# A change to a kernel

A Trainium2 kernel in Tile. Each change is traced through the code before it is run; then its result is given, and at the end why.

## The inputs

The reference program's inputs, by name, type and shape:

~~~text
x: float32 [1, 4096, 512]
ctx_1024: float32 [1, 3202, 512]
itok_BxS2_4_31999: int32 [1, 3202]
ctxb_2048x64: float32 [1, 3202, 64]
L0_xattn_A: float32 [64, 64]
L0_xattn_Bmat: float32 [512, 64]
L0_xattn_Cmat: float32 [64, 512]
L0_xattn_W_in: float32 [512, 512]
L0_xattn_b_in: float32 [512]
L0_xattn_W_qkv: float32 [1536, 512]
L0_xattn_b_qkv: float32 [1536]
L0_xattn_W_o: float32 [512, 512]
L0_xattn_b_o: float32 [512]
L0_xattn_W_prog: float32 [512, 64]
L0_xattn_b_prog: float32 [512]
L0_xattn_g1: float32 [512]
L0_xattn_beta1: float32 [512]
L0_xattn_g2: float32 [512]
L0_xattn_beta2: float32 [512]
~~~

## The kernel

This version passes the check below.

~~~python
from contextlib import ExitStack
import concourse.bass as bass
import concourse.tile as tile
from concourse import mybir
from concourse.masks import make_identity
from concourse._compat import with_exitstack
F32 = mybir.dt.float32
BF16 = mybir.dt.bfloat16
I32 = mybir.dt.int32
AF = mybir.ActivationFunctionType
ALU = mybir.AluOpType
AX = mybir.AxisListType
PSUM = bass.MemoryType.PSUM
DRAM = bass.MemoryType.DRAM
T, S2, H, NH, HD, NS = 4096, 3202, 512, 8, 64, 64
P = 128
NC = H // P
NCH = 26
CK = 124
NDC = NCH // 2
GC = 4
QB = 512
NQB = T // QB
NT = QB // P
QU = QB // 2
LAG = 3
EPS = 1e-5
L = 16
LT = 8
PRE = 2 * LT
NCK = T // L // 2
TOL = 2.0**-21
def keys(c):
    return CK if c < GC else CK - 1
def key0(c):
    return c * (CK - 1) + min(c, GC)
@with_exitstack
def xattn_ssm_kernel(
    ctx: ExitStack,
    tc: tile.TileContext,
    x: bass.AP,
    ctx_in: bass.AP,
    ctxb: bass.AP,
    at: bass.AP,
    bmat: bass.AP,
    cmat: bass.AP,
    w_in: bass.AP,
    b_in: bass.AP,
    wqkv_t: bass.AP,
    b_qkv: bass.AP,
    wo_t: bass.AP,
    b_o: bass.AP,
    wprog_t: bass.AP,
    b_prog: bass.AP,
    g1: bass.AP,
    beta1: bass.AP,
    g2: bass.AP,
    beta2: bass.AP,
    out: bass.AP,
):
    nc = tc.nc
    dram = ctx.enter_context(tc.tile_pool(name="dram", bufs=1, space=DRAM))
    x1d = dram.tile([T, H], F32, name="x1d")
    kd = dram.tile([NC, NDC, P, 2 * CK], F32, name="kd")
    vd = dram.tile([NC, NDC, CK, 2, P], F32, name="vd")
    const = ctx.enter_context(tc.tile_pool(name="const", bufs=1))
    u = const.tile([P, L, NCK], F32, name="u")
    END = NCK - QU // L
    nc.gpsimd.memset(u[NS:, :, END:], 0.0)
    ident = const.tile([P, P], F32, name="ident")
    make_identity(nc, ident)
    zeros = const.tile([P, H], BF16, name="zeros")
    nc.gpsimd.memset(zeros, 0.0)
    ones = const.tile([P, HD], F32, name="ones")
    nc.vector.memset(ones, 1.0)
    neg_half = const.tile([P, 1], F32, name="neg_half")
    nc.gpsimd.memset(neg_half, -0.5)
    g1s = const.tile([P, NC], F32, name="g1s")
    be1s = const.tile([P, NC], F32, name="be1s")
    g2s = const.tile([P, NC], F32, name="g2s")
    be2s = const.tile([P, NC], F32, name="be2s")
    bqkv = const.tile([P, 3 * NC], F32, name="bqkv")
    wc = const.tile([P, NC, NS], F32, name="wc")
    bu = const.tile([P, 1], F32, name="bu")
    rowb = const.tile([P, H], F32, name="rowb")
    modb = const.tile([P, H], F32, name="modb")
    a_t = const.tile([P, P], F32, name="a_t")
    nc.vector.memset(a_t, 0.0)
    actx = ctx.enter_context(ExitStack())
    kv = actx.enter_context(tc.tile_pool(name="kv", bufs=1))
    wq = kv.tile([P, NC, H], F32, name="wq")
    wo = kv.tile([P, NC, H], F32, name="wo")
    ln = actx.enter_context(tc.tile_pool(name="ln", bufs=2))
    def normalize(xt, n, name, later=False, pool=None):
        pool = pool or ln
        st = pool.tile([P, nc.vector.BN_STATS_DIM], F32, tag="st", name=f"st_{name}")
        nc.vector.bn_stats(st[:n], xt[:n])
        mv = pool.tile([P, nc.vector.BN_AGGR_DIM], F32, tag="mv", name=f"mv_{name}")
        nc.vector.bn_aggr(mv[:n], st[:n])
        ve = pool.tile([P, 1], F32, tag="ve", name=f"ve_{name}")
        nc.gpsimd.tensor_scalar(ve[:n], mv[:n, 1:2], EPS, None, ALU.add)
        rstd = pool.tile([P, 1], F32, tag="rstd", name=f"rstd_{name}")
        nc.gpsimd.tensor_tensor(rstd[:n], ve[:n], neg_half[:n], ALU.pow)
        nmr = pool.tile([P, 1], F32, tag="nmr", name=f"nmr_{name}")
        nc.gpsimd.tensor_scalar(
            nmr[:n], mv[:n, 0:1], rstd[:n], -1.0, ALU.mult, ALU.mult
        )
        def scaled():
            xh = pool.tile([P, H], F32, tag="xh", name=f"xh_{name}")
            nc.scalar.activation(
                xh[:n], xt[:n], AF.Identity, bias=nmr[:n], scale=rstd[:n]
            )
            return xh
        return scaled if later else scaled()
    def transposes(pool, tag, xh, n, name):
        tp = pool.tile([P, NC, P], F32, tag=tag, name=f"tp_{name}")
        for c in range(NC):
            nc.tensor.transpose(
                tp[:, c, :n], xh[:n, c * P : (c + 1) * P], ident[:n, :n]
            )
        return tp[:, :, :n]
    xp_ = actx.enter_context(tc.tile_pool(name="xp", bufs=2))
    xnp = actx.enter_context(tc.tile_pool(name="xnp", bufs=2))
    qp = actx.enter_context(tc.tile_pool(name="qp", bufs=6))
    ps_m = actx.enter_context(tc.tile_pool(name="ps_m", bufs=2, space=PSUM))
    qt = {}
    def queries(Q, fetched=None):
        xns = []
        for half in range(2):
            xn = xnp.tile([P, NC, QU], F32, tag="xn", name=f"xn_{Q}_{half}")
            xns.append(xn)
            for t in range(NT // 2):
                r = Q * QB + half * QU + t * P
                if fetched:
                    xt = fetched[:, half * (NT // 2) + t, :]
                else:
                    xt = xp_.tile([P, H], F32, tag="x", name=f"x_{r}", bufs=3)
                    nc.sync.dma_start(xt, x[r : r + P, :])
                    yield False
                scaled = normalize(xt, P, f"x{r}", later=True)
                yield False
                yield False
                xh = scaled()
                yield False
                tp = transposes(ps_m, "m", xh, P, f"x{r}")
                yield True
                nc.scalar.copy(xn[:, :, t * P : (t + 1) * P], tp)
                yield False
                yield False
        for hp in range(NC):
            pq = ps_m.tile([P, 512], F32, tag="m", name=f"pq_{Q}_{hp}")
            for half in range(2):
                for i in range(NC):
                    nc.tensor.matmul(
                        pq[:, half * QU : (half + 1) * QU],
                        wq[:, i, hp * P : (hp + 1) * P],
                        xns[half][:, i, :],
                        start=(i == 0),
                        stop=(i == NC - 1),
                    )
            yield True
            t = qp.tile([P, QB], F32, tag="q", name=f"q_{Q}_{hp}")
            nc.scalar.activation(
                t, pq, AF.Identity, bias=bias[:, hp : hp + 1], scale=HD**-0.5
            )
            qt[Q, hp] = t
            yield False
    prep = ExitStack()
    kps = prep.enter_context(tc.tile_pool(name="kps", bufs=2, space=PSUM))
    wp = prep.enter_context(tc.tile_pool(name="wkv", bufs=1))
    cin = prep.enter_context(tc.tile_pool(name="cin", bufs=3))
    ctp = prep.enter_context(tc.tile_pool(name="cT", bufs=2))
    wsrc = wqkv_t.rearrange("(c p) o -> p c o", p=P)
    bias = const.tile([P, 3 * NC], F32, name="bias")
    wk = wp.tile([P, NC, H], F32, name="wk")
    wv = wp.tile([P, NC, H], F32, name="wv")
    raw = [wp.tile([P, NC, H], F32, name=f"raw_{k}") for k in "qkv"]
    def fetch_w(k, queue, part=slice(0, NC)):
        queue.dma_start(raw[k][:, part], wsrc[:, part, k * H : (k + 1) * H])
    def gain(k, w):
        for i in range(NC):
            nc.vector.tensor_scalar(
                w[:, i, :], raw[k][:, i, :], g1s[:, i : i + 1], None, ALU.mult
            )
    def shift(k):
        pr = ps_m.tile([P, 512], F32, tag="m", name=f"pr_{k}")
        for i in range(NC):
            nc.tensor.matmul(
                pr[0:1, :], be1s[:, i : i + 1], raw[k][:, i, :],
                start=(i == 0), stop=(i == NC - 1),
            )
        yield
        row = wp.tile([1, H], F32, name=f"shift_{k}")
        nc.vector.tensor_copy(row, pr[0:1, :])
        yield
        pb = ps_m.tile([P, 512], F32, tag="m", name=f"pb_{k}")
        for o in range(NC):
            nc.tensor.matmul(
                pb[:, o : o + 1], row[:, o * P : (o + 1) * P], ones[0:1, 0:1],
                start=True, stop=True,
            )
        yield
        nc.vector.tensor_tensor(
            bias[:, k * NC : (k + 1) * NC],
            pb[:, :NC],
            bqkv[:, k * NC : (k + 1) * NC],
            ALU.add,
        )
        yield
    def side():
        fetch_w(0, nc.scalar)
        yield from shift(2)
        win = wp.tile([P, NC, H], F32, name="win")
        nc.scalar.dma_start(win, w_in.rearrange("(c p) i -> p c i", p=P))
        bm = wp.tile([P, NC, NS], F32, name="bm")
        nc.scalar.dma_start(bm, bmat.rearrange("(c p) s -> p c s", p=P))
        bi = wp.tile([P, NC], F32, name="bi")
        nc.scalar.dma_start(bi, b_in)
        gain(0, wq)
        yield from shift(0)
        cb = wp.tile([P, S2 // P, NS], F32, name="cb")
        a = S2 // P * P
        nc.scalar.dma_start(cb, ctxb[:a, :].rearrange("(p c) d -> p c d", p=P))
        cb2 = wp.tile([S2 - a, NS], F32, name="cb2")
        nc.scalar.dma_start(cb2, ctxb[a:, :])
        x0 = wp.tile([P, NT, H], F32, name="x0")
        yield
        nc.vector.tensor_scalar(bias[:, :NC], bias[:, :NC], HD**-0.5, None, ALU.mult)
        nc.scalar.dma_start(rowb, b_o.rearrange("(a h) -> a h", a=1).to_broadcast([P, H]))
        nc.scalar.dma_start(modb, b_prog.to_broadcast([P, H]))
        wp_t = wp.tile([NS, H], F32, name="wp_t")
        nc.scalar.dma_start(wp_t, wprog_t)
        for k in (0, NS):
            nc.scalar.dma_start(a_t[k : k + NS, k : k + NS], at)
        yield
        nc.scalar.dma_start(wo, wo_t.rearrange("(c p) o -> p c o", p=P))
        pw = ps_m.tile([P, 512], F32, tag="m", name="pw")
        for c in range(NC):
            nc.tensor.matmul(
                pw[:NS, :], bm[:, c, :], win[:, c, :], start=(c == 0), stop=(c == NC - 1)
            )
        yield
        wct = wp.tile([NS, H], F32, name="wct")
        nc.vector.tensor_copy(wct, pw[:NS, :])
        yield
        pt = ps_m.tile([P, NC, P], F32, tag="m", name="pt")
        for i in range(NC):
            nc.tensor.transpose(
                pt[:, i, :NS], wct[:, i * P : (i + 1) * P], ident[:NS, :NS]
            )
        yield
        wcr = wp.tile([P, NC, NS], F32, name="wcr")
        nc.vector.tensor_copy(wcr, pt[:, :, :NS])
        for i in range(NC):
            nc.vector.tensor_scalar(
                wc[:, i, :], wcr[:, i, :], g2s[:, i : i + 1], None, ALU.mult
            )
        yield
        pb = ps_m.tile([P, 512], F32, tag="m", name="pb")
        for c in range(NC):
            nc.tensor.matmul(
                pb[:NS, 0:1], bm[:, c, :], bi[:, c : c + 1], start=(c == 0), stop=False
            )
        for i in range(NC):
            nc.tensor.matmul(
                pb[:NS, 0:1], wcr[:, i, :], be2s[:, i : i + 1], start=False, stop=(i == NC - 1)
            )
        yield
        for k in (0, NS):
            nc.vector.tensor_copy(bu[k : k + NS], pb[:NS, 0:1])
        sums = wp.tile([P, NS], F32, name="sums")
        nc.vector.tensor_reduce(sums, cb.rearrange("p c d -> p d c"), AX.X, ALU.add)
        nc.scalar.dma_start(x0, x[:QB, :].rearrange("(t p) h -> p t h", p=P))
        yield
        pm = ps_m.tile([P, 512], F32, tag="m", name="pm")
        for i, t in enumerate((sums, cb2)):
            n = t.shape[0]
            nc.tensor.matmul(
                pm[:NS, 0:1], t, ones[:n, 0:1], start=(i == 0), stop=(i == 1)
            )
        yield
        nc.vector.tensor_scalar(a_t, a_t, 0.5, None, ALU.mult)
        mean = wp.tile([NS, 1], F32, name="mean")
        nc.vector.tensor_scalar(mean, pm[:NS, 0:1], 1.0 / S2, None, ALU.mult)
        yield
        for dst, terms in (
            (modb, [(mean, wp_t)]),
            (rowb, [(bias[:, 2 * NC + c : 2 * NC + c + 1], wo[:, c, :]) for c in range(NC)]),
        ):
            pr = ps_m.tile([P, 512], F32, tag="m", name="pr")
            for i, (left, right) in enumerate(terms):
                nc.tensor.matmul(
                    pr, left.to_broadcast([left.shape[0], P]), right,
                    start=(i == 0), stop=(i == len(terms) - 1),
                )
            yield
            nc.vector.tensor_tensor(dst, pr, dst, ALU.add)
            yield
        yield from queries(0, x0)
    cxs, xhs, cts = {}, {}, {}
    def load_chunk(c):
        if c < NCH:
            n = keys(c)
            xt = cin.tile([CK, H], F32, tag="cx", name=f"cx_{c}", bufs=8)
            nc.sync.dma_start(xt[:n], ctx_in[key0(c) : key0(c) + n, :])
            cxs[c] = xt
    def norm_chunk(c):
        if c < NCH:
            xhs[c] = normalize(cxs.pop(c), keys(c), f"c{c}", pool=cin)
    def turn_chunk(c):
        if c < NCH:
            g, n = c // GC, keys(c)
            if c % GC == 0:
                cts[g] = ctp.tile([P, NC, GC * CK], F32, tag="ct", name=f"ct_{g}")
            o = key0(c) - key0(g * GC)
            copy = nc.vector.tensor_copy if c % 2 else nc.scalar.copy
            copy(cts[g][:, :, o : o + n], transposes(kps, "t", xhs.pop(c), n, f"c{c}"))
    with tc.manual_schedule():
        load_chunk(0)
        nc.scalar.dma_start(g1s, g1)
        fetch_w(2, nc.scalar, slice(0, NC // 2))
        fetch_w(2, nc.sync, slice(NC // 2, NC))
        load_chunk(1)
        load_chunk(2)
        fetch_w(1, nc.scalar)
        load_chunk(3)
        for t, src in ((be1s, beta1), (bqkv, b_qkv), (g2s, g2), (be2s, beta2)):
            nc.sync.dma_start(t, src)
        for c in range(4, 7):
            load_chunk(c)
        norm_chunk(0)
        turn_chunk(0)
        gain(2, wv)
        norm_chunk(1)
        turn_chunk(1)
        norm_chunk(2)
        work = side()
        first = shift(1)
        for c in range(NCH):
            load_chunk(c + 7)
            norm_chunk(c + 3)
            g, n = c // GC, keys(c)
            ct, o = cts[g], key0(c) - key0(g * GC)
            pv = kps.tile([P, 512], F32, tag="v", name=f"pv_{c}")
            for i in range(NC):
                nc.tensor.matmul(
                    pv[:n, :H],
                    ct[:, i, o : o + n],
                    wv[:, i, :],
                    start=(i == 0),
                    stop=(i == NC - 1),
                )
            turn_chunk(c + 2)
            vs = cin.tile([CK, NC, P], F32, tag="vs", name=f"vs_{c}")
            nc.scalar.copy(vs[:n], pv[:n, :H])
            nc.sync.dma_start(
                vd[:, c // 2, :n, c % 2, :].rearrange("h p d -> p h d"), vs[:n]
            )
            if c < GC:
                if c == 1:
                    gain(1, wk)
                for _ in range((0, 1, 1, 2)[c]):
                    next(first)
            else:
                next(work, None)
            if c % GC < GC - 1 and c < NCH - 1:
                continue
            n_g = o + n
            for hp in range(NC):
                pk = kps.tile([P, 512], F32, tag="k", name=f"pk_{g}_{hp}")
                for i in range(NC):
                    nc.tensor.matmul(
                        pk[:, :n_g],
                        wk[:, i, hp * P : (hp + 1) * P],
                        ct[:, i, :n_g],
                        start=(i == 0),
                        stop=(i == NC - 1),
                    )
                ks = cin.tile([P, GC * CK], F32, tag="ks", name=f"ks_{g}_{hp}")
                nc.scalar.activation(
                    ks[:, :n_g], pk[:, :n_g], AF.Identity, bias=bias[:, NC + hp : NC + hp + 1]
                )
                for b in range(g * GC, c + 1, 2):
                    m, k = 2 * keys(b), key0(b) - key0(g * GC)
                    nc.sync.dma_start(kd[hp, b // 2, :, :m], ks[:, k : k + m])
                for _ in range(2 if g > 1 else 1):
                    next(work, None)
        left = sum(1 for _ in work)
        assert left == 0, left
    prep.close()
    lctx = ctx.enter_context(ExitStack())
    ps_s = lctx.enter_context(tc.tile_pool(name="ps_s", bufs=2, space=PSUM))
    ps_b = lctx.enter_context(tc.tile_pool(name="ps_b", bufs=1, space=PSUM))
    ps_o = lctx.enter_context(tc.tile_pool(name="ps_o", bufs=1, space=PSUM))
    accp = actx.enter_context(tc.tile_pool(name="accp", bufs=2))
    op = actx.enter_context(tc.tile_pool(name="op", bufs=6))
    small = actx.enter_context(tc.tile_pool(name="small", bufs=2))
    kp = lctx.enter_context(tc.tile_pool(name="kp", bufs=NDC))
    sp_ = lctx.enter_context(tc.tile_pool(name="sp_", bufs=NDC + LAG + 4))
    o_t = {}
    def scores(w, c):
        n, q = keys(2 * c), w["q"]
        s = ps_s.tile([P, 2, 2, QU], F32, tag="s", name=f"s_{w['name']}_{c}")
        for b in range(2):
            for a in range(2):
                r = slice(a * HD, (a + 1) * HD)
                nc.tensor.matmul(
                    s[:n, a, b, :],
                    kts[(*w["at"][:2], c)][r, b * n : (b + 1) * n],
                    q[r],
                    start=True,
                    stop=True,
                )
        t = sp_.tile([CK, 2, 2, QU], F32, tag="s", name=f"p_{w['name']}_{c}")
        w["s"][c] = t
        w["ps"] = s
        nc.scalar.copy(t[:n], s[:n])
    def running(w, c):
        n, s = keys(2 * c), w["ps"]
        if c == 0:
            w["top"] = w["s"][0]
            return
        before = w["top"]
        if c == 1:
            w["top"] = accp.tile([CK, 2, 2, QU], F32, tag="top", name=f"top_{w['name']}")
        nc.vector.tensor_tensor(w["top"][:n], s[:n], before[:n], ALU.max)
    def maximum(w):
        m = small.tile([P, 2, 2], F32, tag="m", name=f"m_{w['name']}")
        tps = []
        for t in range(2):
            tp = ps_m.tile([P, 2, 2, CK], F32, tag="m", name=f"tt_{w['name']}_{t}")
            tps.append(tp)
            for a in range(2):
                for b in range(2):
                    nc.tensor.transpose(
                        tp[:, a, b, :],
                        w["top"][:, a, b, t * P : (t + 1) * P],
                        ident[:CK, :CK],
                    )
        yield
        for t in range(2):
            nc.vector.tensor_reduce(
                m[:, t, :], tps[t].rearrange("p a b k -> p a (b k)"), AX.X, ALU.max
            )
        yield
        mb = ps_b.tile([P, 2, QU], F32, tag="b", name=f"mb_{w['name']}")
        w["mb"] = mb
        for t in range(2):
            for a in range(2):
                nc.tensor.transpose(
                    mb[:CK, a, t * P : (t + 1) * P],
                    m[:, t, a : a + 1].to_broadcast([P, CK]),
                    ident,
                )
    def subtract(w, c):
        n, t = keys(2 * c), w["s"][c]
        nc.vector.tensor_tensor(
            t[:n],
            t[:n],
            w["mb"][:n].unsqueeze(2).to_broadcast([n, 2, 2, QU]),
            ALU.subtract,
        )
    def weights(w, c):
        n, t = keys(2 * c), w["s"][c]
        nc.scalar.activation(t[:n], t[:n], AF.Exp)
        if w["last"] and c in PE_SUMS:
            return
        before = w.get("acc")
        if before is None:
            w["acc"] = t
            return
        if c == 1:
            w["acc"] = accp.tile([CK, 2, 2, QU], F32, tag="acc", name=f"acc_{w['name']}")
        nc.gpsimd.tensor_tensor(w["acc"][:n], t[:n], before[:n], ALU.add)
    def product(w, c):
        n, t = keys(2 * c), w["s"].pop(c)
        if c == 0:
            w["po"] = ps_o.tile([P, 2, QU], F32, tag="o", name=f"po_{w['name']}")
        for b in range(2):
            for a in range(2):
                nc.tensor.matmul(
                    w["po"][a * HD : (a + 1) * HD, 0, :],
                    vts[(*w["at"][:2], c)][:n, b, a * HD : (a + 1) * HD],
                    t[:n, a, b, :],
                    start=(c == 0 and b == 0),
                    stop=(c == NDC - 1 and b == 1),
                )
        if w["last"] and c in PE_SUMS:
            if c == PE_SUMS[0]:
                w["pd"] = ps_m.tile([P, 512], F32, tag="m", name=f"pd_{w['name']}")
            sums(w["pd"], t, n, c == PE_SUMS[0], False)
    def sums(pd, t, n, start, stop):
        for b in range(2):
            for a in range(2):
                nc.tensor.matmul(
                    pd[a * HD : (a + 1) * HD, :QU],
                    ones[:n],
                    t[:n, a, b, :],
                    start=(start and b == 0),
                    stop=(stop and b == 1),
                )
    def finish_last(w):
        Q, hp, half = w["at"]
        o = op.tile([P, QU], F32, tag="o", name=f"o_{Q}_{hp}_{half}", bufs=12)
        o_t[Q, hp, half] = o
        nc.scalar.copy(o, w["po"][:, 0, :])
        sums(w["pd"], w["acc"], CK, False, True)
        yield
        rd = op.tile([P, QU], F32, tag="rd", name="rd_last", bufs=1)
        for t in range(2):
            nc.vector.reciprocal(
                rd[:, t * P : (t + 1) * P], w["pd"][:, t * P : (t + 1) * P]
            )
            if t == 0:
                yield
        nc.vector.tensor_tensor(o, o, rd, ALU.mult)
        yield
    def finish(w):
        Q, hp, half = w["at"]
        name = w["name"]
        o = op.tile([P, QU], F32, tag="o", name=f"o_{Q}_{hp}_{half}", bufs=12)
        o_t[Q, hp, half] = o
        nc.scalar.copy(o, w["po"][:, 0, :])
        acc = w["acc"]
        both = accp.tile([CK, 2, QU], F32, tag="both", name=f"both_{name}", bufs=1)
        nc.gpsimd.tensor_tensor(both, acc[:, :, 0, :], acc[:, :, 1, :], ALU.add)
        yield False
        yield False
        pd = ps_m.tile([P, 2, 2, CK], F32, tag="m", name=f"pd_{name}")
        for t in range(2):
            for a in range(2):
                nc.tensor.transpose(
                    pd[:, t, a, :], both[:, a, t * P : (t + 1) * P], ident[:CK, :CK]
                )
        yield True
        rd = small.tile([P, 2, 2], F32, tag="rd", name=f"rd_{name}")
        nc.vector.tensor_reduce(rd, pd, AX.X, ALU.add)
        nc.vector.reciprocal(rd, rd)
        wide = op.tile([P, 2, 2, HD], F32, tag="rd", name=f"wide_{name}", bufs=1)
        nc.scalar.copy(wide, rd.unsqueeze(3).to_broadcast([P, 2, 2, HD]))
        yield False
        yield False
        rb = ps_m.tile([P, 512], F32, tag="m", name=f"rb_{name}")
        for t in range(2):
            nc.tensor.transpose(
                rb[:, t * P : (t + 1) * P],
                wide[:, t].rearrange("p a d -> p (a d)"),
                ident,
            )
        yield True
        nc.vector.tensor_tensor(o, o, rb[:, :QU], ALU.mult)
        yield False
    def project(Q, tiles=range(NT), wait=0):
        for _ in range(wait):
            yield False
        for t in tiles:
            r = Q * QB + t * P
            xt = xp_.tile([P, H], F32, tag="x", name=f"xr_{r}", bufs=3)
            nc.sync.dma_start(xt, x[r : r + P, :])
            yield False
            nc.gpsimd.tensor_tensor(xt, xt, rowb, ALU.add)
            pa = ps_m.tile([P, H], F32, tag="m", name=f"pa_{r}")
            for c in range(NC):
                nc.tensor.matmul(
                    pa,
                    o_t[Q, c, t // 2][:, t % 2 * P : (t % 2 + 1) * P],
                    wo[:, c, :],
                    start=(c == 0),
                    stop=(c == NC - 1),
                )
            yield True
            x1 = xp_.tile([P, H], F32, tag="x1", name=f"x1_{r}")
            nc.vector.tensor_tensor(x1, pa, xt, ALU.add)
            scaled = normalize(x1, P, f"y{r}", later=True)
            nc.gpsimd.tensor_tensor(xt, x1, modb, ALU.add)
            yield False
            yield False
            yield False
            xh = scaled()
            yield False
            nc.sync.dma_start(x1d[r : r + P, :], xt)
            tp = transposes(ps_m, "m", xh, P, f"y{r}")
            yield True
            xn = xp_.tile([P, NC, P], F32, tag="xn2", name=f"xn2_{r}", bufs=1)
            nc.scalar.copy(xn, tp)
            yield False
            yield False
            half, c0 = divmod(r // L, NCK)
            hs = slice(half * NS, (half + 1) * NS)
            pu = ps_m.tile([P, P], F32, tag="m", name=f"pu_{r}")
            for c in range(NC):
                nc.tensor.matmul(
                    pu[hs], wc[:, c, :], xn[:, c, :], start=(c == 0), stop=(c == NC - 1)
                )
            yield True
            nc.vector.tensor_scalar(
                u[hs, :, c0 : c0 + P // L].rearrange("s j c -> s c j"),
                pu[hs].rearrange("s (c j) -> s c j", j=L),
                bu[hs],
                2.0,
                ALU.add,
                ALU.mult,
            )
            yield False
    kts, vts = {}, {}
    def load_k(i, c):
        Q, hp, half = units[i]
        if half == 0 or Q == NQB - 1:
            t = kp.tile([P, 2 * CK], F32, tag="k", name=f"k_{Q}_{hp}_{half}_{c}")
            n = 2 * keys(2 * c)
            nc.sync.dma_start(t[:, :n], kd[hp, c, :, :n])
            kts[Q, hp, c] = t
    def load_v(i, c):
        Q, hp, half = units[i]
        if half == 0 or Q == NQB - 1:
            t = kp.tile([CK, 2, P], F32, tag="v", name=f"v_{Q}_{hp}_{half}_{c}")
            n = keys(2 * c)
            nc.sync.dma_start(t[:n], vd[hp, c, :n])
            vts[Q, hp, c] = t
    units = [(Q, hp, half) for Q in range(NQB - 1) for hp in range(NC) for half in range(2)]
    units += [(NQB - 1, hp, half) for half in range(2) for hp in range(NC)]
    steps = [(i, c) for i in range(len(units)) for c in range(NDC)]
    AHEAD, AHEAD_V = 4, 9
    PE_SUMS = range(2, NDC, 2)
    ws, first, rest = {}, [], []
    held = {}
    def at(k):
        if 0 <= k < len(steps):
            return ws[steps[k][0]], steps[k][1]
    def background(more=True):
        for k, g in enumerate((first, rest)):
            for again in range(2):
                if not g or not (more or held.get(k)):
                    break
                was = held.get(k)
                held[k] = next(g[0], None)
                if held[k] is None:
                    g.pop(0)
                    continue
                if not was:
                    break
    x1r = x1d.rearrange("(v c j) o -> v j c o", v=2, j=L)
    outr = out.rearrange("(v c j) o -> v j c o", v=2, j=L)
    counts = (NCK, END)
    sv, rows, xl = {}, {}, []
    LAST = T - QU
    def fetch(j):
        if j not in rows:
            rows[j] = sp_.tile([P, 2, H], F32, tag="s", name=f"row_{j}")
        for v, n in enumerate(counts):
            nc.sync.dma_start(rows[j][:n, v, :], x1r[v, j, :n])
    def last_fetch():
        for g in range(2):
            r = LAST + g * P
            t = xp_.tile([P, H], F32, tag="x", name=f"xr_{r}", bufs=3)
            nc.sync.dma_start(t, x[r : r + P, :])
            xl.append(t)
        t = qp.tile([P, QB], F32, tag="q", name="c2")
        for k in (0, NS):
            nc.sync.dma_start(t[k : k + NS], cmat)
        sv["c2"] = t
        one = sp_.tile([P, 8, NCK], F32, tag="s", name="scan_1")
        sv["th"] = [one[:, i, :] for i in range(2)]
        sv["h"] = [one[:, 2 + i, :] for i in range(3)]
        sv["s"] = [one[:, 5 + i, :] for i in range(2)]
        sv["ok"] = one[:, 7, :]
        two = sp_.tile([P, 1024], F32, tag="s", name="scan_2")
        at_ = 0
        for name, n in (
            ("end0", NCK + 1), ("end1", NCK + 1), ("ul", PRE + 1 + P), ("hw", P), ("hl", P),
            ("sl", P + 1), ("df", NCK), ("thl", P // LT), ("st", P // LT),
            ("top", 1), ("bad", 1), ("badl", 1),
        ):
            sv[name] = two[:, at_ : at_ + n]
            at_ += n
        assert at_ <= 1024
        for g in range(2):
            nc.gpsimd.tensor_tensor(xl[g], xl[g], rowb, ALU.add)
    def terms(q, start):
        z = sv["z"][:, q % 2]
        if q:
            nc.tensor.matmul(z, a_t, u[:, 4 * q - 1 : 4 * q + 3, :], start=True, stop=True)
            return
        if start is not None:
            nc.tensor.matmul(z[:, 0, :], a_t, start, start=True, stop=True)
        nc.tensor.matmul(
            z[:, 1:, :], a_t, u[:, :3, :], start=start is None, stop=True,
            skip_group_check=True,
        )
    def sweep(start, end, fill=0):
        before = None
        for j in range(L):
            if j == 0:
                terms(0, start)
            h = sv["h"][j % 3]
            z = sv["z"][:, j // 4 % 2, j % 4, :]
            if before is not None:
                nc.tensor.matmul(z, a_t, before, start=False, stop=True, skip_group_check=True)
            if j % 4 == 1 and j + 4 < L:
                terms(j // 4 + 1, None)
            elif fill:
                for _ in range(fill):
                    nc.tensor.matmul(
                        sv["fill"], zeros[:, :P], zeros, start=True, stop=True
                    )
            if j == 0 and start is None:
                nc.vector.memset(h, 0.0)
            else:
                th = sv["th"][j % 2]
                nc.scalar.activation(th, z, AF.Tanh, scale=0.5)
                nc.vector.scalar_tensor_tensor(h, th, 1.0, z, ALU.add, ALU.mult)
            before = h
            if j < L - 1:
                yield j, h
        nc.vector.tensor_tensor(end[:, 1:], h, u[:, L - 1, :], ALU.add)
        nc.vector.tensor_copy(end[NS:, 0:1], end[:NS, NCK : NCK + 1])
        yield j, h
    def states(j, h):
        s = sv["s"][j % 2]
        nc.gpsimd.tensor_tensor(s, h, u[:, j, :], ALU.add)
        return s
    def products(j, s):
        for v, n in enumerate(counts):
            r = slice(v * NS, (v + 1) * NS)
            nc.tensor.matmul(sv["py"][j % 2][v], s[r, :], sv["c2"][r], start=True, stop=True)
    def outputs(j):
        py, t, y = sv["py"][j % 2], rows[j], sv["y"][:, j % 2, :]
        n = counts[1]
        if j % 3 < 2:
            nc.scalar.activation(y, py[1], AF.Copy, scale=0.5)
            nc.gpsimd.tensor_tensor(t[:n, 1, :], y[:n], t[:n, 1, :], ALU.add)
        for v in range(1 if j % 3 < 2 else 2):
            nc.vector.scalar_tensor_tensor(
                t[: counts[v], v, :], py[v][: counts[v]], 0.5, t[: counts[v], v, :],
                ALU.mult, ALU.add,
            )
        nc.sync.dma_start(outr[0, j], t[:, 0, :])
        nc.sync.dma_start(outr[1, j, :n], t[:n, 1, :])
    def largest(new):
        top = sv["top"]
        nc.vector.tensor_reduce(top, new, AX.X, ALU.max, apply_absolute_value=True)
        nc.vector.tensor_scalar(top, top, TOL, None, ALU.mult)
    def differ(new, old, n, bad):
        top, df, ok = sv["top"], sv["df"][:, :n], sv["ok"][:, :n]
        nc.vector.tensor_tensor(df, new, old, ALU.subtract)
        nc.vector.tensor_scalar(ok, df, top, None, ALU.is_le)
        nc.vector.tensor_scalar(df, df, -1.0, None, ALU.mult)
        nc.vector.tensor_scalar(df, df, top, None, ALU.is_le)
        nc.vector.tensor_tensor(ok, ok, df, ALU.mult)
        nc.vector.tensor_reduce(bad, ok, AX.X, ALU.add, negate=True)
        nc.vector.tensor_scalar(bad, bad, float(n), None, ALU.add)
    def main_scan():
        ends = sv["end0"], sv["end1"]
        sv["z"] = ps_s.tile([P, 2, 4, NCK], F32, tag="s", name="z")
        for end in ends:
            nc.vector.memset(end[:NS, 0:1], 0.0)
        n = PRE + 1 - L
        nc.vector.tensor_copy(sv["ul"][:NS, :n], u[NS:, L - n :, END - 2])
        nc.vector.tensor_copy(sv["ul"][:NS, n : PRE + 1], u[NS:, :, END - 1])
        yield
        for _ in sweep(None, ends[1], 2):
            yield
        s = None
        for j, h in sweep(ends[1][:, :NCK], ends[0]):
            if j:
                products(j - 1, s)
            s = states(j, h)
            if j > 1:
                outputs(j - 2)
            yield
        products(L - 1, s)
        largest(ends[0][:, 1:])
        outputs(L - 2)
        yield
        differ(ends[0][:, 1:], ends[1][:, 1:], NCK, sv["bad"])
        yield
        outputs(L - 1)
        yield
    def last_products(cs):
        for c in cs:
            for g in range(2):
                nc.tensor.matmul(
                    sv["py"][0][g], o_t[NQB - 1, c, 1][:, g * P : (g + 1) * P], wo[:, c, :],
                    start=(c == 0), stop=(c == NC - 1),
                )
    def last_rows(w):
        yield from finish_last(w)
        last_products([NC - 1])
        yield
        tiles = range(2)
        x1s, scaled, tps, pus = [], [], [], []
        ul, hw, hl, sl, th = (sv[k] for k in ("ul", "hw", "hl", "sl", "thl"))
        def x1_(g):
            x1 = xp_.tile([P, H], F32, tag="x1", name=f"x1_l{g}")
            x1s.append(x1)
            nc.vector.tensor_tensor(x1, sv["py"][0][g], xl[g], ALU.add)
        def turn(g):
            tps.append(transposes(ps_m, "m", xhs[g], P, f"yl{g}"))
        xns = [sv["xn"][:, g, :].rearrange("p (c k) -> p c k", c=NC) for g in tiles]
        def steps_(g):
            pu = ps_m.tile([P, P], F32, tag="m", name=f"pu_l{g}")
            pus.append(pu)
            for c in range(NC):
                nc.tensor.matmul(
                    pu[g * NS : (g + 1) * NS], wc[:, c, :], xns[g][:, c, :],
                    start=(c == 0), stop=(c == NC - 1),
                )
        def kept(g):
            hs = slice(g * NS, (g + 1) * NS)
            nc.vector.tensor_scalar(
                ul[hs, PRE + 1 :], pus[g][hs], bu[hs], 2.0, ALU.add, ALU.mult
            )
        xhs = []
        x1_(0)
        yield
        scaled.append(normalize(x1s[0], P, "yl0", later=True))
        yield
        x1_(1)
        yield
        xhs.append(scaled[0]())
        scaled.append(normalize(x1s[1], P, "yl1", later=True))
        yield
        turn(0)
        yield
        xhs.append(scaled[1]())
        nc.scalar.copy(xns[0], tps[0])
        yield
        turn(1)
        steps_(0)
        yield
        nc.scalar.copy(xns[1], tps[1])
        kept(0)
        nc.vector.tensor_copy(ul[NS:, : PRE + 1], ul[:NS, P:])
        yield
        steps_(1)
        for g in tiles:
            nc.gpsimd.tensor_tensor(xl[g], x1s[g], modb, ALU.add)
            nc.sync.dma_start(x1d[LAST + g * P : LAST + (g + 1) * P, :], xl[g])
        yield
        kept(1)
        zl = ps_m.tile([P, PRE // LT + 1, P], F32, tag="m", name="zl")
        for i in range(PRE // LT + 1):
            nc.tensor.matmul(
                zl[:, i, :], a_t, ul[:, i * LT : i * LT + P], start=(i == 0), stop=True,
                skip_group_check=True,
            )
        yield
        before = None
        for t in range(PRE + LT):
            i, j = divmod(t, LT)
            z = zl[:, i, j::LT]
            if before is not None:
                nc.tensor.matmul(z, a_t, before, start=False, stop=True, skip_group_check=True)
            h = (hl if i == PRE // LT else hw)[:, j::LT]
            nc.scalar.activation(th, z, AF.Tanh, scale=0.5)
            nc.vector.scalar_tensor_tensor(h, th, 1.0, z, ALU.add, ALU.mult)
            if t == PRE:
                nc.vector.tensor_tensor(sv["st"], hw[:, LT - 1 :: LT], ul[:, PRE :: LT][:, : P // LT], ALU.add)
            before = h
            yield
        nc.vector.tensor_tensor(sl[:, 1:], hl, ul[:, PRE + 1 :], ALU.add)
    def last_outputs(name):
        sl = sv["sl"]
        for g in range(2):
            hs = slice(g * NS, (g + 1) * NS)
            py = ps_m.tile([P, H], F32, tag="m", name=f"py_{name}_{g}")
            sv["pyl", g] = py
            nc.tensor.matmul(py, sl[hs, 1:], sv["c2"][hs], start=True, stop=True)
        if name == "a":
            neighbours()
            largest(sl[:, : P : LT])
        for g, queue in enumerate((nc.sync, nc.scalar)):
            nc.vector.scalar_tensor_tensor(
                xl[g], sv["pyl", g], 0.5, xl[g], ALU.mult, ALU.add
            )
            queue.dma_start(out[LAST + g * P : LAST + (g + 1) * P, :], xl[g])
    def neighbours():
        sl = sv["sl"]
        nc.vector.tensor_copy(sl[:NS, 0:1], sv["end0"][NS:, END : END + 1])
        nc.vector.tensor_copy(sl[NS:, 0:1], sl[:NS, P:])
    LAST_AT = {2: 0, 3: 1, 12: 2}
    scan = main_scan()
    with tc.manual_schedule():
        for g in range(AHEAD):
            load_k(*steps[g])
        for g in range(len(steps) + NDC + LAG + 2):
            b = g - NDC - LAG
            if g + AHEAD < len(steps):
                load_k(*steps[g + AHEAD])
            if 0 <= b + AHEAD_V < len(steps):
                load_v(*steps[b + AHEAD_V])
            if g < len(steps):
                i, c = steps[g]
                Q, hp, half = units[i]
                if c == 0:
                    ws[i] = dict(
                        name=f"{Q}_{hp}_{half}", at=units[i], s={}, last=i == len(units) - 1,
                        q=qt[Q, hp][:, half * QU : (half + 1) * QU],
                    )
                    if (hp, half) == (1, 1) and Q + 1 < NQB:
                        rest.append(queries(Q + 1))
            now, prev, sub, exp, mul = at(g), at(g - 1), at(b), at(b - 1), at(b - 2)
            ends = {k: at(g - k)[0] for k in (1, 2, 3) if at(g - k) and at(g - k)[1] == NDC - 1}
            if 3 in ends and sub:
                subtract(*sub)
            if prev:
                running(*prev)
            if exp:
                weights(*exp)
            k = g - len(steps)
            if k == 0:
                assert not rest
                last_fetch()
            if k == 1:
                next(scan)
                yb = ps_s.tile([P, 2, H], F32, tag="s", name="py")
                sv["py"] = [[yb[:, v, :] for v in range(2)]]
            if k in LAST_AT:
                last_products([LAST_AT[k]])
            if now:
                scores(*now)
            if 3 not in ends and sub:
                subtract(*sub)
            if 2 in ends:
                next(ends[2]["max"])
            if mul:
                product(*mul)
                if mul[1] == NDC - 1 and not mul[0]["last"]:
                    first.append(finish(mul[0]))
                    if mul[0]["at"] == (NQB - 1, NC - 1, 0):
                        rest.append(project(NQB - 1, range(NT // 2), wait=8))
                    elif mul[0]["at"][1:] == (NC - 1, 1):
                        rest.insert(0, project(mul[0]["at"][0]))
            for j in range(2 * k - 10, 2 * k - 8):
                if 0 <= j < L:
                    fetch(j)
            if 3 in ends:
                next(ends[3]["max"], None)
            background(more=1 not in ends)
            if 1 in ends:
                ends[1]["max"] = maximum(ends[1])
                next(ends[1]["max"])
        assert not first and not rest
        more = sp_.tile([P, 2, H], F32, tag="s", name="xn_l")
        sv["xn"] = more
        sv["y"] = sp_.tile([P, 2, H], F32, tag="s", name="y_l")
        sv["py"].append(
            [
                ps_b.tile([P, H], F32, tag="b", name="py_b"),
                ps_o.tile([P, H], F32, tag="o", name="py_o"),
            ]
        )
        sv["fill"] = sv["py"][1][0]
        for _ in last_rows(ws[len(units) - 1]):
            next(scan, None)
        for _ in scan:
            pass
        last_outputs("a")
        differ(sv["sl"][:, : P : LT], sv["st"], P // LT, sv["badl"])
        pbad = ps_m.tile([P, H], F32, tag="m", name="pbad")
        for i, t in enumerate((sv["bad"], sv["badl"])):
            nc.tensor.matmul(
                pbad[0:1, 0:1], t, ones[:, 0:1], start=(i == 0), stop=(i == 1)
            )
        nbad = small.tile([1, 1], I32, tag="nbad", name="nbad")
        nc.vector.tensor_copy(nbad, pbad[0:1, 0:1])
    n = nc.values_load(nbad[0:1, 0:1], min_val=0, max_val=P * (NCK + P // LT))
    with tc.If(n > 0):
        e = sv["end0"]
        with tc.For_i(0, 2 * NCK, 1):
            for _ in sweep(e[:, :NCK], e):
                pass
        for j, h in sweep(e[:, :NCK], e):
            fetch(j)
            products(j, states(j, h))
            outputs(j)
        nc.vector.tensor_copy(sv["sl"][:NS, 0:1], e[NS:, END : END + 1])
        with tc.For_i(0, 2 * P // LT, 1):
            sl, th, h = sv["sl"], sv["thl"], sv["hw"][:, : P // LT]
            for j in range(LT):
                z = sv["z"][:, j // 4, j % 4, : P // LT]
                nc.tensor.matmul(z, a_t, sl[:, j : j + P - LT + 1 : LT], start=True, stop=True)
                nc.scalar.activation(th, z, AF.Tanh, scale=0.5)
                nc.vector.scalar_tensor_tensor(h, th, 1.0, z, ALU.add, ALU.mult)
                nc.vector.tensor_tensor(
                    sl[:, 1 + j : 2 + j + P - LT : LT],
                    h,
                    sv["ul"][:, PRE + 1 + j : PRE + 2 + j + P - LT : LT],
                    ALU.add,
                )
            nc.vector.tensor_copy(sl[NS:, 0:1], sl[:NS, P:])
        for g in range(2):
            nc.sync.dma_start(xl[g], x1d[LAST + g * P : LAST + (g + 1) * P, :])
        last_outputs("r")
def _columns(a):
    return a.reshape(-1, P).T
_L = "L0_xattn_"
_INS = [
    ("x", lambda a: a[0]),
    ("ctx_1024", lambda a: a[0]),
    ("ctxb_2048x64", lambda a: a[0]),
    (_L + "A", lambda a: a.T),
    (_L + "Bmat", None),
    (_L + "Cmat", None),
    (_L + "W_in", None),
    (_L + "b_in", _columns),
    (_L + "W_qkv", lambda a: a.T),
    (_L + "b_qkv", _columns),
    (_L + "W_o", lambda a: a.T),
    (_L + "b_o", None),
    (_L + "W_prog", lambda a: a.T),
    (_L + "b_prog", lambda a: a.reshape(1, -1)),
    (_L + "g1", _columns),
    (_L + "beta1", _columns),
    (_L + "g2", _columns),
    (_L + "beta2", _columns),
]
def kernel(**inputs):
    import numpy as _np
    import concourse.bacc as _bacc
    import concourse.tile as _tile
    from concourse import mybir as _mybir
    from concourse.bass_utils import run_bass_kernel_spmd as _run
    nc = _bacc.Bacc("TRN2", target_bir_lowering=False, num_devices=1)
    arrays, args = {}, []
    for name, lay in _INS:
        a = _np.asarray(inputs[name])
        a = _np.ascontiguousarray(lay(a) if lay else a)
        arrays[f"in_{name}_dram"] = a
        args.append(
            nc.dram_tensor(
                f"in_{name}_dram", a.shape, _mybir.dt.from_np(a.dtype), kind="ExternalInput"
            ).ap()
        )
    args.append(nc.dram_tensor("out_dram", (T, H), F32, kind="ExternalOutput").ap())
    with _tile.TileContext(nc) as tc:
        xattn_ssm_kernel(tc, *args)
    r = _run(nc, [arrays], core_ids=[0])
    return r.results[0]["out_dram"].reshape(1, T, H)
~~~

## The check

Each version is built for the chip and then run in the instruction-level simulator with its race detector on. The run must end, and the outputs must be finite and agree with the reference within bounds. A version can fail by a data race, a semaphore race, a deadlock, NaN or inf, wrong values, a read of memory that it has not written, or a refusal by the build. The simulator fills memory that was never written with NaN and refuses most reads of bytes that still belong to an earlier tile. Tile gives a tile its slot at its first write; tiles of one tag take their slots in the order in which the code first writes them, while other ready work may be reordered; a deadlock over slots is found when the kernel is built.

## Change 1, to the kernel above

~~~diff
--- before.py
+++ after.py
@@ -413,10 +413,10 @@
                 )
         t = sp_.tile([CK, 2, 2, QU], F32, tag="s", name=f"p_{w['name']}_{c}")
         w["s"][c] = t
-        w["ps"] = s
+        w.setdefault("ps", {})[c] = s
         nc.scalar.copy(t[:n], s[:n])
     def running(w, c):
-        n, s = keys(2 * c), w["ps"]
+        n, s = keys(2 * c), w["ps"].pop(c)
         if c == 0:
             w["top"] = w["s"][0]
             return
@@ -620,7 +620,9 @@
     units = [(Q, hp, half) for Q in range(NQB - 1) for hp in range(NC) for half in range(2)]
     units += [(NQB - 1, hp, half) for half in range(2) for hp in range(NC)]
     steps = [(i, c) for i in range(len(units)) for c in range(NDC)]
-    AHEAD, AHEAD_V = 4, 9
+    AHEAD, AHEAD_V = 5, 10
+    VL = 2
+    TO = 0
     PE_SUMS = range(2, NDC, 2)
     ws, first, rest = {}, [], []
     held = {}
@@ -880,66 +882,98 @@
         nc.vector.tensor_copy(sl[NS:, 0:1], sl[:NS, P:])
     LAST_AT = {2: 0, 3: 1, 12: 2}
     scan = main_scan()
+    mxs = []
     with tc.manual_schedule():
         for g in range(AHEAD):
             load_k(*steps[g])
-        for g in range(len(steps) + NDC + LAG + 2):
-            b = g - NDC - LAG
-            if g + AHEAD < len(steps):
-                load_k(*steps[g + AHEAD])
-            if 0 <= b + AHEAD_V < len(steps):
-                load_v(*steps[b + AHEAD_V])
-            if g < len(steps):
-                i, c = steps[g]
-                Q, hp, half = units[i]
-                if c == 0:
-                    ws[i] = dict(
-                        name=f"{Q}_{hp}_{half}", at=units[i], s={}, last=i == len(units) - 1,
-                        q=qt[Q, hp][:, half * QU : (half + 1) * QU],
-                    )
-                    if (hp, half) == (1, 1) and Q + 1 < NQB:
-                        rest.append(queries(Q + 1))
-            now, prev, sub, exp, mul = at(g), at(g - 1), at(b), at(b - 1), at(b - 2)
-            ends = {k: at(g - k)[0] for k in (1, 2, 3) if at(g - k) and at(g - k)[1] == NDC - 1}
-            if 3 in ends and sub:
-                subtract(*sub)
-            if prev:
-                running(*prev)
-            if exp:
-                weights(*exp)
-            k = g - len(steps)
-            if k == 0:
-                assert not rest
-                last_fetch()
-            if k == 1:
-                next(scan)
-                yb = ps_s.tile([P, 2, H], F32, tag="s", name="py")
-                sv["py"] = [[yb[:, v, :] for v in range(2)]]
-            if k in LAST_AT:
-                last_products([LAST_AT[k]])
-            if now:
-                scores(*now)
-            if 3 not in ends and sub:
-                subtract(*sub)
-            if 2 in ends:
-                next(ends[2]["max"])
-            if mul:
-                product(*mul)
-                if mul[1] == NDC - 1 and not mul[0]["last"]:
-                    first.append(finish(mul[0]))
-                    if mul[0]["at"] == (NQB - 1, NC - 1, 0):
-                        rest.append(project(NQB - 1, range(NT // 2), wait=8))
-                    elif mul[0]["at"][1:] == (NC - 1, 1):
-                        rest.insert(0, project(mul[0]["at"][0]))
-            for j in range(2 * k - 10, 2 * k - 8):
-                if 0 <= j < L:
-                    fetch(j)
-            if 3 in ends:
-                next(ends[3]["max"], None)
-            background(more=1 not in ends)
-            if 1 in ends:
-                ends[1]["max"] = maximum(ends[1])
-                next(ends[1]["max"])
+        ended = made = None
+        for slot in range(0, len(steps) + NDC + LAG + 3, 2):
+            both = slot, slot + 1
+            for g in both:
+                b = g - NDC - LAG
+                if g + AHEAD < len(steps):
+                    load_k(*steps[g + AHEAD])
+                if 0 <= b + AHEAD_V < len(steps):
+                    load_v(*steps[b + AHEAD_V])
+                if g < len(steps):
+                    i, c = steps[g]
+                    Q, hp, half = units[i]
+                    if c == 0:
+                        ws[i] = dict(
+                            name=f"{Q}_{hp}_{half}", at=units[i], s={}, last=i == len(units) - 1,
+                            q=qt[Q, hp][:, half * QU : (half + 1) * QU],
+                        )
+                        if (hp, half) == (1, 1) and Q + 1 < NQB:
+                            rest.append(queries(Q + 1))
+            def sub_(*which):
+                for g in [both[x] for x in which] if which else both:
+                    if at(g - NDC - LAG):
+                        subtract(*at(g - NDC - LAG))
+            def S_():
+                for g in both:
+                    if at(g):
+                        scores(*at(g))
+                    k = g - len(steps)
+                    if k == 0:
+                        assert not rest
+                        last_fetch()
+                    if k == 1:
+                        next(scan)
+                        yb = ps_s.tile([P, 2, H], F32, tag="s", name="py")
+                        sv["py"] = [[yb[:, v, :] for v in range(2)]]
+                    if k in LAST_AT:
+                        last_products([LAST_AT[k]])
+            def max_(*which):
+                for g in [both[x] for x in which] if which else both:
+                    if at(g):
+                        running(*at(g))
+            def exp_(*which, off=0):
+                for g in [both[x] for x in which] if which else both:
+                    if at(g - NDC - LAG - off):
+                        weights(*at(g - NDC - LAG - off))
+            def pv_():
+                for g in both:
+                    mul = at(g - NDC - LAG - VL)
+                    if mul:
+                        product(*mul)
+                        if mul[1] == NDC - 1 and not mul[0]["last"]:
+                            first.append(finish(mul[0]))
+                            if mul[0]["at"] == (NQB - 1, NC - 1, 0):
+                                rest.append(project(NQB - 1, range(NT // 2), wait=8))
+                            elif mul[0]["at"][1:] == (NC - 1, 1):
+                                rest.insert(0, project(mul[0]["at"][0]))
+                    k = g - len(steps)
+                    for j in range(2 * k - 10, 2 * k - 8):
+                        if 0 <= j < L:
+                            fetch(j)
+            def bg_():
+                background()
+            def tt_():
+                w = next((at(g - TO)[0] for g in both if at(g - TO) and at(g - TO)[1] == NDC - 1), None)
+                if w:
+                    w["max"] = maximum(w)
+                    next(w["max"])
+                    mxs.append(w)
+            def red_():
+                if mxs and mxs[0].get("st", 0) == 0 and mxs[0].get("new") != slot:
+                    next(mxs[0]["max"])
+                    mxs[0]["st"] = 1
+            def mb_():
+                if mxs and mxs[0].get("st", 0) == 1:
+                    next(mxs[0]["max"], None)
+                    mxs.pop(0)
+            S_()
+            sub_(0)
+            max_(0)
+            sub_(1)
+            max_(1)
+            red_()
+            exp_()
+            pv_()
+            mb_()
+            bg_()
+            bg_()
+            tt_()
         assert not first and not rest
         more = sp_.tile([P, 2, H], F32, tag="s", name="xn_l")
         sv["xn"] = more
~~~

### Trace

1. Hunks in order.
 - `scores`/`running`: the score PSUM tile (pool `ps_s`, tag "s", 2 bufs) is now kept in a dict under `c` and popped by `running`.
 - Constants: `AHEAD` 4→5, `AHEAD_V` 9→10 (tags "k" and "v" of `kp`, 13 bufs each). `VL = 2`, `TO = 0`, `mxs` are new.
 - Main loop: two steps per slot. Order is S_, sub 0, max 0, sub 1, max 1, red_, exp_, pv_, mb_, bg_, bg_, tt_. Touched: `ps_s`, `sp_` (20 bufs), `ps_m` tag "m" (2 bufs), `ps_b` tag "b" (1 buf), `ps_o`. The `more=1 not in ends` argument of `background` is gone.

2. Score tiles. Slot 0 writes `ps[0]` and `ps[1]`, then `running(0)` pops 0 and `running(1)` pops 1. At a unit boundary, slot 12 holds step 12 (unit 0, c=12) and step 13 (unit 1, c=0), in different dicts. Two tiles are live with 2 bufs. The next pair waits for the ACT copies and for `running`, both issued earlier. The lookup closes on `w.setdefault("ps", {})[c] = s`.

3. `sp_` slots. Slot s writes p tiles s and s+1. Products issued before it reach (s-1)-18 = s-19. Live tiles are s-18 to s+1, which is 20, and `bufs=NDC + LAG + 4` is 20. This fits exactly, since `pv_` subtracts 16 + `VL` = 18.

4. K and V loads. A K load for step g+5 needs scores(g-8), already issued. A V load for j = b+11 (b of the even step) in the last query block needs product(b-2), issued in the same slot's `pv_`. The sync queue waits there. Product b-2 needs V of b-2, loaded long before, so no cycle appears.

5. Does `w["mb"]` arrive before its first use? Unit i ends at e = 13i+12 and its first subtract is at e+4. For even e: tt_ in slot e, red_ and mb_ in slot e+2, use in slot e+4. For odd e: tt_ in slot e-1, mb_ in slot e+1, use in slot e+3 by `sub_(1)`. `new` is never set, so `None != slot` lets red_ run. The name exists in time.

6. Does the single `ps_b` slot become free in time? The previous unit's last subtract is at e+3. For even e it is in slot e+2, before mb_. For odd e, for example i=1 with e=25, mb_ runs in slot 26 while unit 0's c=12 subtract is at step 28, in slot 28. PE therefore waits at mb for a DVE instruction written later. In slot 26 both background lists are empty (`finish` first appears at step 30), and that subtract needs nothing from PE after mb. With queues advancing separately, this first case can resolve. It becomes a cycle if a DVE instruction between needs PE work behind mb; background work is the candidate.

7. What can background hold when tt_ comes? `background` makes one `next` per call, or two when the former yield was True. Two calls per slot. For `finish`: calls give N1, N2, N3 (True, pd), N4+N5, N6 (True, rb), N7+end. It starts on a slot's first call, so True falls on calls 3 and 5, both first calls. Nothing of it is held at a slot's end.

8. `queries`: per tile 6 calls, transposes held on call 5, consumed on call 6. Then pq tiles are held at calls 25 to 28, so a slot may end with one held. Its consumer is `nc.scalar.activation`, on ACT. ACT's earlier exps need subtracts that stand before red_ on DVE, so this holding alone does not close a loop.

9. `project`, inserted when product of unit 8Q+7 ends: step 13·7+12+18 = 121 for Q=0, slot 120. By then `queries(1)`, appended at step 39 (slot 38) with 29 calls, is done. Calls: 1 load, 2 pa (True), 3 x1/normalize plus a pass, 4 pass, 5 scaled, 6 tp (True), 7 copy plus pass, 8 pu (True), 9 u plus the next tile's load, 10 pa (True). Held yields fall on even calls, the slot's last call. Calls 9 and 10 are in slot 120+8 = 128.

10. Is there a tt_ in slot 128? Unit 9 ends at 13·9+12 = 129. `w = next((at(g - TO)[0] for g in both ...` with both = (128, 129) finds it. So after the second bg_ of slot 128, PE has pa for r=128 in one of the two "m" slots, unread. `maximum` then writes `tps[0]` and `tps[1]`, both tag "m":
 - `tps[0]` takes the free slot.
 - `tps[1]` needs pa's slot, released only after `nc.vector.tensor_tensor(x1, pa, xt, ALU.add)`.

11. Where is that add? It is call 11, in slot 130's bg_. The DVE queue in slot 130 has sub, sub, max, then red_, then the add. red_ issues `nc.vector.tensor_reduce(m[:, t, :], tps[t]...` for t=0 and t=1. The t=1 reduce waits for PE's `tps[1]` transposes. Those wait for pa's release, which waits for the add, which stands behind the reduce on DVE. The Trainium skill's PSUM page says the VectorE queue is strict FIFO, so the chip cannot pass the reduce. The loop sits under `tc.manual_schedule()`, so the written order is taken as each engine's order; the printed lines do not show its implementation.

12. Did the old code avoid this? It called `background(more=1 not in ends)` just before `maximum`. With `more` false, only a held generator advanced, so pa was consumed before both "m" slots were requested. The new `bg_` always calls `background()` with `more=True`. The guard is gone, and nothing replaces it.

13. Could another "m" slot be free? `ps_m` has `bufs=2`, and all its tiles share tag "m". `first` is empty in slot 128: unit 7's finish ran in slots 120 to 124, and unit 8's comes at step 134. Exactly pa and `tps[0]` occupy the slots. Slot 142 repeats the pattern: unit 10 ends at 142, and call 24 holds pu, whose reader is also on DVE.

14. Remaining places. Step range: the last slot is 850, covering g to 851, and the last product is at 831+18 = 849, so every unit finishes. New operands: none, as the engines and shapes are unchanged.

15. Weighing. The name and index changes close. The `ps_b` order in step 6 is suspect but may drain. The cycle of steps 10 and 11 is formed by slot order alone, independent of timing: PE waits for slot "m", its release is behind a DVE reduce, and that reduce waits for PE. Slot deadlocks are found at build, before any numbers exist. The forecast is a deadlock; the residual doubt is whether the manual schedule keeps DVE's written order.

Verdict before the run: it deadlocks (chance of passing: 5 in 100).

### Result

The version deadlocked.

~~~text
DeadlockException: Deadlock detected!
Tile v_0_2_0_9_2667 (needed by I-2668, InstDMACopy from kernel.py::618) is waiting for a slot of tag 'v' of pool 'kp' (bufs=13); all of that tag's slots are held by v_0_1_0_10_2082, v_0_1_0_11_2084, v_0_1_0_12_2126, v_0_1_0_9_2040, v_0_2_0_0_2453, v_0_2_0_1_2457, v_0_2_0_2_2501, v_0_2_0_3_2503, v_0_2_0_4_2545, v_0_2_0_5_2547, v_0_2_0_6_2599, v_0_2_0_7_2601, v_0_2_0_8_2665.
Tile tt_0_2_0_1_2660 (needed by I-2661, InstMatmult from kernel.py::435) is waiting for a slot of tag 'm' of pool 'ps_m' (bufs=2); all of that tag's slots are held by pq_1_3_2645, tt_0_2_0_0_2655.
If the tiles on a line above must be live at the same time, raise bufs= for their tag or give some of them another tag.
  line 1070, in kernel: with _tile.TileContext(nc) as tc:
~~~

## Trying a fix

Unit (0,2,0) ends at step 64, so `tt_()` in slot 64 asks both `ps_m` slots. `queries(1)` starts in slot 38; its call 28, the last of slot 64, leaves `pq_1_3` unread. `tt_0_2_0_0` takes the other slot and `tt_0_2_0_1` waits. The reader is call 29's activation in slot 66, behind ACT's copy of scores 66, and PE issues those scores behind the blocked transposes: a cycle that step 8 dismissed. The waiting `v_0_2_0_9` follows, as product 48 stands behind them too. Steps 10 to 12 find the same slip for `pa` in slot 128; dropping `more=1 not in ends` set both off. Held tiles must be read before `maximum`. One flush inside `tt_` covers `pq`, `pa` and `pu` and keeps both `bg_` calls.

~~~diff
--- before.py
+++ after.py
@@ -952,4 +952,5 @@
                 w = next((at(g - TO)[0] for g in both if at(g - TO) and at(g - TO)[1] == NDC - 1), None)
                 if w:
+                    background(more=False)
                     w["max"] = maximum(w)
                     next(w["max"])
~~~

With `more=False` only a held generator advances, once, to its reader, so both `ps_m` slots have their releases written before `maximum`. The next call then does only the following piece, so background work keeps its pace. Remaining risk: for odd units `mb` waits in `ps_b` for a subtract one slot later, and V loads wait for a product of their own slot. Recounted, no DVE work between needs PE behind `mb`, and `sp_` fits its 20 exactly. Chance of passing: 83 in 100.

The patched version passed the check.

The run confirms that, with the flush, every slot wait resolves and all checks pass; the patched version was not run on a chip. The patch cures the fault: the held reader now stands before `maximum`, and both `bg_()` calls stay. It gives up letting that reader run after the tail transposes. For odd units `mb_()` still asks for `ps_b` one slot before the subtract that frees it. The pass shows that this wait drains.

## Why change 1 failed

The deciding rule comes from the message and the code. A PSUM slot is released by its tile's last use, and the manual schedule keeps each engine's written order, so while all of a tag's slots are held, a tile of that tag may be asked for only where that order lets the last use of a held tile run first. The first kernel secured this with `background(more=1 not in ends)` just before `maximum`: at a unit's end it advanced only a generator that held a tile.

On a chip. The build stops while the instructions are being ordered, so no program exists and nothing reaches a chip.

The trace in hindsight. The forecast was right. Steps 10 and 12 decided it: the unguarded second `bg_()` leaves an "m" tile unread, and `maximum` wants both slots. The instance was wrong, since the build stops at slot 64, before slot 128.

Step 8 is false where it says "this holding alone does not close a loop". It counted the held calls correctly (25 to 28) but looked only at the exps on ACT, not at the score copies ahead of the reader. The slot of `tt_0_2_0_0` does not come free either: its reduce in slot 66 stands on DVE behind the maximum of `running` for step 66, which needs the same blocked scores.

Steps 10, 11 and 15 find the right hazard but close the loop wrongly. `tps[1]` can take either slot, and the t=0 reduce, which stands ahead of the t=1 reduce, would release that of `tps[0]`. What blocks both readers on DVE is the maximum of `running` ahead of `red_()`, which needs score matmuls that stand on PE behind the `tps[1]` transposes.

The result settles the doubt of step 15 about the unprinted manual schedule, as far as order is concerned. The `ps_b` order of step 6 is still in the patched version, which passed, so it drains. The patched version also passed slot 128, where the flush reads `pa` before `maximum`.

To carry over. When a reordered loop interleaves a generator with code that takes every slot of a shared tag, count the generator's calls to each point where that code runs. For any tile left unread there, check everything ahead of its reader on the reader's own engine, copies of later matmuls included.
